# A change to a kernel

A Trainium2 kernel in raw Bass. Each change is traced through the code before it is run; then its result is given, and at the end why.

## The inputs

From the reference program:

~~~python
kernel_name = 'mk_early_fusion_d1_tok_img256_r4_c775e1'
~~~

The reference program's inputs, by name, type and shape:

~~~text
x: float32 [16, 1, 96, 96]
txt: float32 [16, 128, 64]
L0_tok_conv_w: float32 [4, 1, 2, 2]
L0_tok_conv_b: float32 [4]
L0_tok_wq: float32 [64, 64]
L0_tok_bq: float32 [64]
L0_tok_wk: float32 [64, 64]
L0_tok_bk: float32 [64]
L0_tok_wv: float32 [64, 64]
L0_tok_bv: float32 [64]
L0_tok_wo: float32 [64, 64]
L0_tok_bo: float32 [64]
L0_attn_base_phases: float32 [2048, 64]
L0_attn_Wk1: float32 [64, 64]
L0_attn_bk1: float32 [64]
L0_attn_Wk2: float32 [64, 32]
L0_attn_bk2: float32 [32]
L0_attn_Wq1: float32 [64, 64]
L0_attn_bq1: float32 [64]
L0_attn_Wq2: float32 [64, 32]
L0_attn_bq2: float32 [32]
L0_attn_Wvc: float32 [64, 64]
L0_attn_bvc: float32 [64]
L0_attn_Wvp: float32 [64, 64]
L0_attn_bvp: float32 [64]
L0_attn_Wg1: float32 [64, 16]
L0_attn_bg1: float32 [16]
L0_attn_Wg2: float32 [16, 2]
L0_attn_bg2: float32 [2]
L0_attn_ln_g: float32 [64]
L0_attn_ln_b: float32 [64]
L0_attn_Wo: float32 [64, 64]
L0_attn_bo: float32 [64]
L0_ffn_Wg: float32 [64, 8]
L0_ffn_bg: float32 [8]
L0_ffn_W1: float32 [8, 64, 256]
L0_ffn_b1: float32 [8, 256]
L0_ffn_W2: float32 [8, 256, 64]
L0_ffn_b2: float32 [8, 64]
~~~

## The kernel

This version passes the check below. Parts that the changes do not touch are left out, as marked.

~~~python
from contextlib import ExitStack
import numpy as np
import concourse.bass as bass
from concourse import mybir
F32 = mybir.dt.float32
F32R = mybir.dt.float32r
ACT = mybir.ActivationFunctionType
ALU = mybir.AluOpType
AX = mybir.AxisListType
B, IMG, D, TXT = 16, 96, 64, 128
CH = 4
PATCH = (IMG // 2) ** 2 // D
SI = CH * PATCH
SC = SI // 2
L = SI + TXT
NP = B // 2
COLS = NP * L
NWIN = COLS // 128
GW = [3, 4, 4, 4, 2]
NG = len(GW)
# ... lines 21 to 26 stand in the diff
MEND = MOFF[2] + L - 256
TAIL = L - 256
EPS = 1e-5
WARM_UP = 6
CONV = [(0, 2), (2, 4), (4, 8)]
CONV_SET = [0, 0, 1, 1, 2, 2, 2, 2]
LAST_PAIR = [(GC[g] + 128 * GW[g] - 1) // L for g in range(NG)]
# ... lines 34 to 37 left out
ROUND = 1.5 * 2.0 ** 23
PI32 = 3.1415925
COL = {}
# ... lines 41 to 43 left out
    COL[_name] = (sum(n for _, n in COL.values()), _n)
# ... lines 45 to 53 left out
BANKS = {
    "qkv": [(0, 1)] * NP, "scores": [(2 + 2 * (b % 2),) for b in range(NP)], "mix": [(7,)] * NP,
    "tok_out": [(6,)] * NP, "hidden": [(2,)] * NP, "values": [(0,)] * NP, "content": [(1,)] * NP,
    "phases": [(4,)] * NP, "memory": [(2 + 2 * (b % 2),) for b in range(NP)], "recall": [(1,)] * NP,
# ... lines 58 to 64 stand in the diff
PAIR_AT = {
    "qkv": (0, 0), "scores": (1, 1), "exps": (1, 4.7), "probs_n": (2, 0.5), "probs_t": (2, 4.5),
    "mix": (3, 3), "tok_out": (4, 4), "hidden": (9, 8), "phases": (10, 7.5), "phase_abs": (11, 0.4),
# ... lines 68 to 75 left out
FIRST_AT = {
# ... lines 77 to 80 left out
LATER_AT = {
# ... lines 82 to 85 left out
EXPERT_AT = {
# ... lines 87 to 91 left out
EXPERTS = 28
LN1_SHIFT = [0, 0, 0, 0, 0]
SHIFT = [0, 1, 1, 1, 1]
def make_plan():
    plan = []
# ... lines 97 to 100 left out
    plan += [(0.5 + t // 2, 0.01, "taps", t) for t in range(6)]
    for b in range(NP):
        plan += [(slot + b, order, stage, b) for stage, (slot, order) in PAIR_AT.items()]
# ... lines 104 to 116 stand in the diff
                 w2_d, b2_d, sel_d, out):
    with ExitStack() as ctx:
        def sb(name, shape, dt=F32):
            return ctx.enter_context(nc.sbuf_tensor(name, shape, dt))
        def sem(name):
            return ctx.enter_context(nc.semaphore(name))
# ... lines 123 to 126 left out
        ident = sb("ident", [128, 128])
# ... lines 128 to 133 left out
        w1 = sb("w1", [128, E * HID])
        w2 = sb("w2", [128, 16, 64])
        b2 = sb("b2", [16, 128])
        minus_half = sb("minus_half", [128, 8])
        phase = sb("phase", [128, 2, L])
        turns = sb("turns", [128, L])
        turn_p = sb("turn_p", [128, 2, L])
        turn_n = sb("turn_n", [128, 2, L])
        arena = sb("arena", [128, 4, 1024])
        flat = arena[:, :, :].rearrange("p a b -> p (a b)")
# ... lines 144 to 165 stand in the diff
        xn = sb("xn", [128, 2, 512])
        xn2 = sb("xn2", [128, 2, 512])
        xt = sb("xt", [128, COLS])
# ... lines 169 to 176 left out
        wo_c = sb("wo_c", [128, 128])
        bo_b = sb("bo_b", [128, 64])
        shift = sb("shift", [128, 2])
        hid = sb("hid", [128, 2, 2, L])
        trig = sb("trig", [128, 2, COLS])
        vc = sb("vc", [128, NP, 384])
        cons = trig[:, 0, :]
        ones = sb("ones", [128, 2 * L])
# ... lines 185 to 194 left out
        lg = sb("lg", [128, 8, 8])
        eq = sb("eq", [128, 8, 8])
        k1 = sb("k1", [128, 2, 8, 8])
        k2 = sb("k2", [128, 2, 8, 8])
        top = sb("top", [128, 4, 8])
# ... lines 200 to 210 stand in the diff
                                          "txt", "ident", "mask", "w1", "w2", "b2", "diag")}
        S = {n: sem(n) for n in (
# ... lines 213 to 215 left out
            "zeros", "hid_mm", "hid_sb", "vp_mm", "vp_used", "vc_mm", "vc_sb", "ph_mm", "ph_sb",
            "ph_abs", "trig_sb", "cum_sb", "pos_sb", "reduced", "base_abs", "base_trig", "base_n", "consts",
# ... lines 218 to 230 stand in the diff
            return pix[:, v, tap, PATCH * (lo - 4 * v):PATCH * (hi - 4 * v)].rearrange("p (b s) -> p b s", s=PATCH)
        def col(name, i=0, lo=0, hi=128):
            c = COL[name][0] + i
            return cols[lo:hi, c:c + 1]
# ... lines 235 to 242 left out
        def blocks(ap, width=64):
            return ap.rearrange("p (k d) -> p k d", d=width)
        def spread(ap, n, width=64):
            return ap.unsqueeze(2).to_broadcast([128, n, width])
        def over(ap, n):
            return ap.unsqueeze(1).to_broadcast([128, n, ap.shape[-1]])
        def nb(g):
            return 2 * GW[g]
        def cut(g):
            return slice(GC[g], GC[g] + 128 * GW[g])
        def added(g, e):
            return (E - 1) * g + e
        def xt_steps(g):
            return [range(w, min(w + 2, GW[g])) for w in range(0, GW[g], 2)]
        XT_DONE = [sum(len(xt_steps(k)) for k in range(g + 1)) for g in range(NG)]
# ... lines 258 to 260 left out
        def _(sp):
# ... lines 262 to 268 left out
            for h in range(2):
# ... lines 270 to 273 left out
                sp.dma_start(gate_w[r, h, :], spl_cols("gate")[r, :]).then_inc(ld["diag"], 16)
            sp.dma_start(attw[:, :], attw_d).then_inc(ld["attw"], 16)
            sp.dma_start(mask[:, 0:MOFF[2]], const_d[:, 128:128 + MOFF[2]]).then_inc(ld["mask"], 16)
            sp.dma_start(mask[128 - TAIL:128, MOFF[2]:MEND], const_d[0:TAIL, 128 + MOFF[2]:128 + MEND])\
                .then_inc(ld["mask"], 16)
            sp.dma_start(mask[0:128 - TAIL, MOFF[2]:MEND], const_d[TAIL:128, 128 + MOFF[2]:128 + MEND])\
                .then_inc(ld["mask"], 16)
# ... lines 281 to 303 stand in the diff
                        sp.dma_start(dst.rearrange("(w p) d -> p w d", p=128), src).then_inc(S["stored"], 16)
            sp.wait_ge(S["stored"], 16 * 2 * NG)
        @block.gpsimd
        def _(pool):
            steps = [0]
            def link(ins):
                steps[0] += 1
                ins.then_inc(S["pchain"], 1)
                pool.wait_ge(S["pchain"], steps[0])
            link(pool.memset(ones[:, :], 1.0))
            pool.memset(ones[:, L:L + 1], 0.0).then_inc(S["consts"], 1)
            link(pool.memset(minus_half[:, :], -0.5))
            link(pool.memset(vc_w[:, :, :], 0.0))
# ... lines 317 to 327 stand in the diff
                                   minus_half[:, 0:nb(g)], ALU.pow).then_inc(rstd_ok[kind], 1)
            for stage, i in PLAN["pool"]:
# ... lines 330 to 344 left out
                elif stage == "streams":
                    pool.wait_ge(S["cum_sb"], i + 1)
                    link(pool.tensor_tensor(cum[:, i % 2, :, :], cum[:, i % 2, :, :], turn_n[:, :, :], ALU.mult))
                    pool.tensor_tensor(h0s[:, i, :], cum[:, i % 2, 0, :], cum[:, i % 2, 1, :],
                                       ALU.add).then_inc(S["pos_sb"], 1)
                elif stage == "ln2_stats":
# ... lines 351 to 363 stand in the diff
            act.dma_start(ident[:, :], const_d[:, 0:128]).then_inc(ld["ident"], 16)
            act.dma_start(rows[:, :], rows_d).then_inc(ld["rows"], 16)
            act.dma_start(phase[:, :, :], phase_d).then_inc(ld["phase"], 16)
# ... lines 367 to 369 left out
            def first_tap(s):
                lo, hi = CONV[s]
# ... lines 372 to 376 left out
            for stage, i in PLAN["act"]:
# ... lines 378 to 475 left out
                elif stage == "route_t":
                    act.wait_ge(S["route_d"], i + 1)
                    act.activation(tl[:, i, 0:nb(i)], dl[:, i, 0:nb(i)], ACT.Tanh, scale=0.5)\
                        .then_inc(S["route_t"], 1)
                elif stage == "bias_t":
# ... lines 481 to 507 stand in the diff
            steps = [0]
            def link(ins):
                steps[0] += 1
                ins.then_inc(S["vchain"], 1)
                dve.wait_ge(S["vchain"], steps[0])
            dve.wait_ge(ld["cols"], 16)
            dve.wait_ge(ld["pix0"], 16)
            def conv_tap(s, tap):
                lo, hi = CONV[s]
# ... lines 517 to 557 left out
            def pick(n, values, one_hot, best):
                link(dve.tensor_reduce(best, values, AX.X, ALU.max))
                link(dve.tensor_tensor(eq[:, 0:n, :], values, spread(best, n, 8), ALU.is_equal))
                link(dve.tensor_tensor(eq[:, 0:n, :], eq[:, 0:n, :], over(row("rank"), n), ALU.mult))
                link(dve.tensor_reduce(top[:, 3, 0:n], eq[:, 0:n, :], AX.X, ALU.max))
                link(dve.tensor_tensor(one_hot, eq[:, 0:n, :], spread(top[:, 3, 0:n], n, 8), ALU.is_equal))
            for stage, i in PLAN["dve"]:
# ... lines 565 to 678 left out
                elif stage == "attn_out":
# ... lines 680 to 683 left out
                    dve.tensor_tensor(blocks(ns[:, i % 2, 0:n]), blocks(ps[:, bank("attn_out", i), 0:n]), spread(rstd[:, 1, i, 0:nb(i)], nb(i)),
                                      ALU.mult).then_inc(S["h1_ps"], 1)
                    dve.wait_ge(S["h1_ps"], i + 1)
                    dve.tensor_tensor(res[:, cut(i)], ns[:, i % 2, 0:n], res[:, cut(i)], ALU.add).then_inc(S["h1_sb"], 1)
                elif stage == "ln3_stats":
# ... lines 689 to 745 stand in the diff
            reader = {}
            def take(bank, read_out, count):
                if bank in reader:
                    pe.wait_ge(*reader[bank])
                reader[bank] = (S[read_out], count)
# ... lines 751 to 754 left out
            for stage, i in PLAN["pe"]:
# ... lines 756 to 817 left out
                        take(bank(stage, i, s), "xt2_sb" if second else "xt_sb", XT_DONE[i] - len(xt_steps(i)) + s + 1)
# ... lines 819 to 918 left out
                elif stage == "route":
                    pe.wait_ge(S["xt2_sb"], XT_DONE[i])
                    take(bank("route", i), "lg_sb", i + 1)
                    for w in range(GW[i]):
                        c = GC[i] + 128 * w
                        ins = pe.matmul(ps[:, bank("route", i), 16 * w:16 * w + 16], xt[:, c:c + 128], diag(gate_w),
# ... lines 925 to 932 stand in the diff
                    pe.wait_ge(S["centre"], 1)
                    pe.wait_ge(S["fold_in"], 1)
                    take(bank("fold", i), "bo_b", 1)
                    pe.matmul(ps[:, bank("fold", i), 0:128], centre[:, :], wo_g[:, :], start=True, stop=True)
                    pe.matmul(ps[:, bank("fold", i), 128:192], ln_b[:, :], attw[0:64, 128:192], start=True, stop=True)\
                        .then_inc(S["fold_mm"], 1)
                elif stage == "bias_t":
                    pe.wait_ge(ld["b2"], 16)
                    pe.wait_ge(ld["ident"], 16)
# ... lines 942 to 980 stand in the diff
def _diagonal(a):
    out = np.zeros((128, 128), np.float32)
# ... lines 983 to 985 left out
def kernel(**inputs):
# ... lines 987 to 996 left out
    col = {
# ... lines 998 to 1050 left out
~~~

## The check

Each version is built for the chip and then run in the instruction-level simulator with its race detector on. The run must end, and the outputs must be finite and agree with the reference within bounds. A version can fail by a data race, a semaphore race, a deadlock, NaN or inf, wrong values, a read of memory that it has not written, or a refusal by the build. The simulator fills memory that was never written with NaN and refuses most reads of bytes that still belong to an earlier tile. The race detector takes semaphore waits and drains, with what follows from them, as order. Queue order serves between TensorE's matmuls and transposes, except in the row-tile case below; on another engine it does not order a compute instruction's write after an earlier compute instruction's read, whatever the distance. It also counts as data races, when nothing orders them, two engines on one PSUM bank and 32-partition quadrant, reads included; two matmuls from different row tiles of one tiling mode into one bank and quadrant; and two Pool instructions in which different Q7 cores both read or both write the same 16 partitions, the cores being counted from each operand's start partition. A wait on an engine's compute instruction covers its earlier compute instructions. Most reads of SBUF or PSUM bytes last written under another tensor's name are refused, padding included.

## Change 1, to the kernel above

~~~diff
--- before.py
+++ after.py
@@ -21,6 +21,18 @@
 GC = [128 * sum(GW[:g]) for g in range(NG)]
 assert sum(GW) == NWIN
 E, HID = 8, 256
+SG = [1, 2]
+DG = [0, 3, 4]
+NS, ND = len(SG), len(DG)
+assert sorted(SG + DG) == list(range(NG)) and all(GW[g] == 4 for g in SG)
+TILE = 512
+CAP = 256 * 4 * NS
+NU = ((2 * CAP + E * (TILE - 1)) // TILE + 1) // 2
+SLOTS = E * CAP + (2 * NU - 2 * CAP // TILE) * TILE
+WROW = HID + 132
+STEPS = [("dense", e) for e in range(E)] + [("unit", u) for u in range(NU)]
+STEPS += [("dense", d) for d in range(E, E * ND)]
+STEP_OF = {name: n for n, name in enumerate(STEPS)}
 MCH = [(m, min(128, L - m)) for m in range(0, L, 128)]
 CHUNK = [(0, 0), (128, 128), (L - 128, 256)]
 MOFF = [0, L, 2 * L - 128]
@@ -58,7 +70,8 @@
     "h0_t": [(6,)] * NG, "xn_t": [(7, 6)] * NG, "mix_gate": [(6,)] * NG, "combine": [(6, 7)] * NG,
     "norm_s": [(6,)] * NG, "attn_out": [(7,)] * NG, "xn2_t": [(7, 6)] * NG, "route": [(6,)] * NG,
     "weights_t": [(6,)] * NG, "finish": [(7,)] * NG, "bias_t": [(6,)], "fold": [(7,)],
-    "expert": [(0, 2)] * (NG * E), "expert_out": [(4 + i % 2,) for i in range(NG * E)],
+    "expert": [(0, 2)] * len(STEPS), "expert_out": [(4 + i % 2,) for i in range(len(STEPS))],
+    "rank": [(6,)] * NS, "unit_t": [(7,)] * NU, "unit_b": [(6,)] * NU,
 }
 def bank(stage, i, k=0):
     return BANKS[stage][i][k]
@@ -104,13 +117,22 @@
     plan += [(slot, order, "trig", b) for b, (slot, order) in enumerate(TRIG_AT)]
     for g in range(NG):
         plan += [(slot + LAST_PAIR[g] + LN1_SHIFT[g], order, stage, g) for stage, (slot, order) in LN1_AT.items()]
-        start = EXPERTS + E * g
-        steps = FIRST_AT if g == 0 else LATER_AT
-        plan += [(slot + start + SHIFT[g], order, stage, g) for stage, (slot, order) in steps.items()]
-        for e in range(E):
-            plan += [(slot + start + e, order, stage, E * g + e) for stage, (slot, order) in EXPERT_AT.items()]
-        plan += [(start + SHIFT[g] - 2, 10.2, "wide", g), (start + E + 1, 10.7, "finish", g),
-                 (start + E + 1, 10.8, "store", g)]
+        plan += [(28 + LAST_PAIR[g] + slot / 8, order, stage, g) for stage, (slot, order) in FIRST_AT.items()
+                 if stage != "weights_t"]
+        if g in SG:
+            plan += [(28.2 + LAST_PAIR[g], 1, "rank", SG.index(g)), (28.2 + LAST_PAIR[g], 2, "scatter", SG.index(g))]
+        else:
+            plan += [(30 + LAST_PAIR[g], 11, "weights_t", g), (61.5 if g == DG[2] else 30 + LAST_PAIR[g], 12, "wide", g)]
+    for n, (kind, d) in enumerate(STEPS):
+        t = 45 + n
+        plan += [(t, 4, "expert", n), (t + 1, 5, "expert_out", n)]
+        if kind == "unit":
+            plan += [(t - 2, 1, "load", d), (t - 1, 1, "unit_t", d), (t + 2, 3, "unit_b", d), (t + 2, 4, "ystore", d)]
+        elif d % E == E - 1:
+            plan += [(t + 1, 6, "finish", DG[d // E]), (t + 1, 7, "store", DG[d // E])]
+    plan.append((44, 0, "tiles", 0))
+    for k in range(NS):
+        plan += [(60 + 2 * k, 1, "gather", k), (61 + 2 * k, 2, "merge", k), (61 + 2 * k, 3, "store", SG[k])]
     return [(stage, i) for _, _, stage, i in sorted(plan)]
 PLAN = {name: make_plan() for name in ("sp", "pool", "act", "dve", "pe")}
 def fusion_block(nc, x_a, x_b, cols_d, tokw_d, phase_d, rows_d, attw_d, spl_d, txt_d, const_d, w1_d,
@@ -144,22 +166,30 @@
         hidden_e = arena
         pix = flat[:, 0:1152].rearrange("p (v t b s) -> p v t (b s)", v=2, t=4, b=4)
         table = sb("table", [128, 1])
+        nought = flat[:, 2048:3072]
         centre, wo_g = flat[:, 1152:1280], flat[:, 1280:1408]
         ln_b = flat[0:64, 1408:1536]
-        featf = sb("feat", [128, NP, SI])
+        early = sb("early", [128, 5632])
+        def part(lo, *shape):
+            n = int(np.prod(shape))
+            names = "abcd"[:len(shape)]
+            sizes = {names[k]: shape[k] for k in range(1, len(shape))}
+            return early[:, lo:lo + n].rearrange(f"p ({' '.join(names)}) -> p {' '.join(names)}", **sizes)
+        featf = part(0, NP, SI)
         feat = featf[:, :, :].rearrange("p b (c s) -> p b c s", c=CH)
-        qs = sb("qs", [128, 3, SI])
-        ks = sb("ks", [128, 3, SI])
+        qs, ks = part(1152, 3, SI), part(1584, 3, SI)
         y = sb("y", [128, 2, 2, L])
         cum = sb("cum", [128, 2, 2, L])
-        vs = sb("vs", [128, 4, 256])
-        probs = sb("probs", [128, 2, 4, SI])
-        probs_t = sb("probs_t", [128, 2, 2, 2 * SI])
+        vs = part(2016, 4, 256)
+        probs, probs_t = part(3040, 2, 4, SI), part(4192, 2, 2, 2 * SI)
         mem = sb("mem", [128, 2, 2, MEND])
         negmax = sb("negmax", [128, 2, 4])
         rsum = sb("rsum", [128, 2, 4])
         rinv = sb("rinv", [128, 2, 4])
-        mixed = sb("mixed", [128, 2, SI])
+        mixed = part(5344, 2, SI)
+        xs = part(0, 3, 4, 128)
+        wu = part(1536, 3, 2, WROW)
+        xg = part(1536 + 6 * WROW, 2, TILE)
         h0s = sb("h0s", [128, NP, L])
         h0f = h0s[:, :, :].rearrange("p b l -> p (b l)")
         res = sb("res", [128, NWIN * 128])
@@ -200,11 +230,47 @@
         dl = sb("dl", [128, NG, 8])
         tl = sb("tl", [128, NG, 8])
         wsp = sb("wsp", [128, 4, 16])
+        picks = sb("picks", [128, NS, 2, 8, E])
+        chosen = sb("chosen", [128, NS, 64])
+        before = sb("before", [128, 128])
+        home = sb("home", [128, E])
+        home_2 = sb("home_2", [128, E])
+        tile_no = sb("tile_no", [128, 2 * NU])
+        keep = sb("keep", [128, E, 9])
+        upto = sb("upto", [128, NS, E, 9])
+        rank = sb("rank", [128, 8, 8])
+        at = sb("at", [128, 2, 8, 8])
+        slot = sb("slot", [128, NS, 2, 8], mybir.dt.uint32)
+        share = sb("share", [128, NS, 2, 8])
+        row_f = sb("row_f", [128, NS, 2, 8])
+        y_row = sb("y_row", [128, NS, 2, 8], mybir.dt.uint32)
+        lead = sb("lead", [128, E])
+        odds = sb("odds", [128, 2, 8])
+        gaps = sb("gaps", [128, NS, 2, 8])
+        tiles = sb("tiles", [128, E])
+        jump = sb("jump", [128, E])
+        ends = sb("ends", [128, E])
+        past = turns[:, 0:2 * NU * E].rearrange("p (t e) -> p t e", e=E)
+        moved = phase[:, 0, 0:2 * NU * E].rearrange("p (t e) -> p t e", e=E)
+        gap_of = phase[:, 1, 0:128 * NS].rearrange("p (r e) -> p r e", e=E)
+        owner = sb("owner", [128, 2 * NU])
+        moves = sb("moves", [128, 2 * NU])
+        where = sb("where", [128, NU, 4], mybir.dt.int32)
+        back = vc[:, :, :].rearrange("p b c -> p (b c)")[:, 0:1024 * NS].rearrange("p (g j c) -> p g j c", g=NS, j=2)
+        x_slots = nc.dram_tensor("x_slots", [SLOTS, 64], F32, kind="Internal").ap()
+        y_slots = nc.dram_tensor("y_slots", [2 * NU * TILE, 64], F32, kind="Internal").ap()
+        w_of = nc.dram_tensor("w_of", [E, 128, WROW], F32, kind="Internal").ap()
         wt = sb("wt", [64, 2, 128])
         scaled = sb("scaled", [128, 2, 512])
         acc = sb("acc", [128, 2, 512])
-        b2_col = sb("b2_col", [128, E])
-        wide = sb("wide", [128, 2, E, 512])
+        b2_col = sb("b2_col", [128, E, 2])
+        wide_1 = sb("wide_1", [128, E, 128 * GW[DG[1]]])
+        wide_m = sb("wide_m", [128, E * 128 * max(GW[DG[0]], GW[DG[2]])])
+        wide_0 = wide_m[:, 0:E * 128 * GW[DG[0]]].rearrange("p (e c) -> p e c", e=E)
+        wide_2 = wide_m[:, 0:E * 128 * GW[DG[2]]].rearrange("p (e c) -> p e c", e=E)
+        wide = [wide_0, wide_1, wide_2]
+        yt = wide_m[:, 0:2 * TILE].rearrange("p (n c) -> p n c", n=2)
+        ys = wide_m[:, 2 * TILE:4 * TILE].rearrange("p (n c) -> p n c", n=2)
         rows_of = [nc.dram_tensor(f"rows_of{g}", [16, 128 * GW[g]], F32, kind="Internal").ap() for g in range(NG)]
         ps = ctx.enter_context(nc.psum_tensor("ps", [128, 8, 512], F32))
         ld = {n: sem("ld_" + n) for n in ("pix0", "pix1", "pix2", "cols", "tokw", "phase", "rows", "attw", "spl",
@@ -218,13 +284,18 @@
             "mem_mm", "mem_sb", "rec_mm", "rec_sb", "comb_mm", "comb_sb", "ns_mm", "ns_sb",
             "ao_mm", "h1_ps", "h1_sb", "lg_mm", "route_d", "route_t", "route_w", "wt_mm", "wt_sb", "b2_mm", "b2_sb",
             "e1_mm", "gelu", "e2_mm", "scaled_sb", "acc_sb", "stored",
-            "tap0", "rows_out", "centre", "fold_in", "fold_mm", "wo_c", "bo_b", "shift",
+            "tap0", "rows_out", "chosen", "rk_mm", "ranks", "slots", "where", "w_of", "y_rows", "nought",
+            "clear", "ut_mm", "xg_sb", "yt_sb", "ub_mm", "ys_sb", "merged", "centre", "fold_in", "fold_mm", "wo_c", "bo_b", "shift",
             "fin_mm", "out_sb", "vchain", "pchain", "lg_sb")}
         wide_ld = [sem(f"wide_ld{q}") for q in range(E // 2)]
         var_ok = [sem(f"var{k}") for k in range(3)]
         centred = [sem(f"centred{k}") for k in range(3)]
         rstd_ok = [sem(f"rstd{k}") for k in range(3)]
         xn_ok = [sem(f"xn{k}") for k in range(3)]
+        y_st = [sem(f"y_st{k}") for k in range(2)]
+        scat = [sem(f"scat{k}") for k in range(NS)]
+        gath = [sem(f"gath{k}") for k in range(NS)]
+        unit_ld = [sem(f"unit_ld{k}") for k in range(3)]
         def pixels(s, tap):
             lo, hi = CONV[s]
             v = lo // 4
@@ -281,23 +352,64 @@
             sp.dma_start(w1[:, :], w1_d).then_inc(ld["w1"], 16)
             sp.dma_start(w2[:, :, :], w2_d).then_inc(ld["w2"], 16)
             sp.dma_start(b2[:, :], b2_d[0:16, :]).then_inc(ld["b2"], 16)
+            table_of = w_of.rearrange("e p c -> p e c")
+            b1 = COL["b1"][0]
+            sp.dma_start(table_of[:, :, 0:HID], w1_d.rearrange("p (e c) -> p e c", e=E)).then_inc(S["w_of"], 16)
+            sp.dma_start(table_of[:, :, HID:HID + 128], w2_d.rearrange("p (e c) d -> p e (c d)", e=E))\
+                .then_inc(S["w_of"], 16)
+            sp.dma_start(table_of[:, :, HID + 128:HID + 130], cols_d[:, b1:b1 + 2 * E].rearrange("p (e c) -> p e c", e=E))\
+                .then_inc(S["w_of"], 16)
+            sp.wait_ge(S["nought"], 1)
+            sp.dma_start(x_slots.rearrange("(p r) d -> p (r d)", p=128).rearrange("p (n c) -> p n c", c=1024),
+                         nought.unsqueeze(1).to_broadcast([128, SLOTS // 2048, 1024])).then_inc(S["clear"], 16)
             for stage, i in PLAN["sp"]:
-                if stage == "wide":
-                    n = 128 * GW[i]
-                    sp.wait_ge(S["wt_sb"], i + 1)
+                if stage == "bias_t":
+                    sp.wait_ge(S["b2_sb"], 1)
+                    sp.dma_start(table_of[:, :, HID + 130:HID + 132], b2_col[:, :, :]).then_inc(S["w_of"], 16)
+                elif stage == "load":
+                    if i == 0:
+                        sp.wait_ge(S["w_of"], 16 * 4)
+                        sp.wait_ge(S["tok_mm"], NP)
+                        sp.wait_ge(S["where"], 1)
+                        for k in range(NS):
+                            sp.wait_ge(scat[k], 16 * 16)
+                    if i >= 3:
+                        sp.wait_ge(S["yt_sb"], i - 2)
+                    for h in range(2):
+                        first = sp.value_load(where[0:1, i, h:h + 1], min_val=0, max_val=SLOTS - TILE)
+                        e = sp.value_load(where[0:1, i, 2 + h:3 + h], min_val=0, max_val=E - 1)
+                        sp.dma_start(xs[:, i % 3, :, 64 * h:64 * h + 64], x_slots[bass.ds(first, TILE), :]
+                                     .rearrange("(c p) d -> p c d", p=128)).then_inc(unit_ld[i % 3], 16)
+                        sp.dma_start(wu[:, i % 3, h, :], w_of[bass.ds(e, 1), :, :].rearrange("a p d -> p (a d)"))\
+                            .then_inc(unit_ld[i % 3], 16)
+                elif stage == "ystore":
+                    sp.wait_ge(S["ys_sb"], i + 1)
+                    for h in range(2):
+                        first = TILE * (2 * i + h)
+                        sp.dma_start(y_slots[first:first + TILE, :].rearrange("(c p) d -> p c d", p=128),
+                                     ys[:, i % 2, :].rearrange("p (c h d) -> p c h d", h=2, d=64)[:, :, h, :])\
+                            .then_inc(y_st[i % 2], 16)
+                elif stage == "wide":
+                    n, k = 128 * GW[i], DG.index(i)
+                    sp.wait_ge(S["wt_sb"], k + 1)
                     for w in range(GW[i]):
-                        sp.dma_start(rows_of[i][:, 128 * w:128 * w + 128], wt[16 * w:16 * w + 16, i % 2, :])\
+                        sp.dma_start(rows_of[i][:, 128 * w:128 * w + 128], wt[16 * w:16 * w + 16, k % 2, :])\
                             .then_inc(S["rows_out"], 16)
-                    if i >= 2:
-                        sp.wait_ge(S["scaled_sb"], E * (i - 1))
-                    sp.wait_ge(S["rows_out"], 16 * sum(GW[:i + 1]))
+                    if k == 2:
+                        sp.wait_ge(S["scaled_sb"], E)
+                        for n_ in range(2):
+                            sp.wait_ge(y_st[n_], 32 * ((NU + 1 - n_) // 2))
+                    sp.wait_ge(S["rows_out"], 16 * sum(GW[g] for g in DG[:k + 1]))
                     for q in range(E // 2):
                         for h in range(2):
                             src = rows_of[i][8 * h + 2 * q:8 * h + 2 * q + 2, :].unsqueeze(0).to_broadcast([64, 2, n])
-                            sp.dma_start(wide[64 * h:64 * h + 64, i % 2, 2 * q:2 * q + 2, 0:n], src)\
+                            sp.dma_start(wide[k][64 * h:64 * h + 64, 2 * q:2 * q + 2, :], src)\
                                 .then_inc(wide_ld[q], 16)
                 elif stage == "store":
-                    sp.wait_ge(S["out_sb"], i + 1)
+                    if i in SG:
+                        sp.wait_ge(S["merged"], SG.index(i) + 1)
+                    else:
+                        sp.wait_ge(S["out_sb"], DG.index(i) + 1)
                     for h in range(2):
                         dst = out[COLS * h + GC[i]:COLS * h + GC[i] + 128 * GW[i], :]
                         src = res[:, cut(i)].rearrange("p (w h d) -> p w h d", h=2, d=64)[:, :, h, :]
@@ -317,11 +429,22 @@
             link(pool.memset(g1_w[:, :, :], 0.0))
             link(pool.memset(wsp[:, :, :], 0.0))
             pool.memset(gate_w[:, :, :], 0.0).then_inc(S["zeros"], 1)
+            pool.memset(nought, 0.0).then_inc(S["nought"], 1)
             link(pool.memset(centre[:, :], 0.0))
             pool.memset(centre[0:64, 0:64], -1.0 / 64)
             link(pool.memset(centre[64:128, 64:128], -1.0 / 64))
             pool.wait_ge(ld["ident"], 16)
             pool.tensor_tensor(centre[:, :], centre[:, :], ident[:, :], ALU.add).then_inc(S["centre"], 1)
+            link(pool.iota(home[:, :], [[CAP, E]], base=0, channel_multiplier=0,
+                           allow_small_or_imprecise_dtypes=True))
+            link(pool.iota(home_2[:, :], [[2 * CAP, E]], base=1 - TILE, channel_multiplier=0,
+                           allow_small_or_imprecise_dtypes=True))
+            link(pool.iota(tile_no[:, :], [[1, 2 * NU]], base=0, channel_multiplier=0,
+                           allow_small_or_imprecise_dtypes=True))
+            link(pool.memset(keep[:, :, :], 1.0))
+            link(pool.memset(keep[:, :, 0:1], 0.0))
+            link(pool.affine_select(before[:, :], ones[:, 0:128], [[1, 128]], ALU.is_gt, 0.0, base=0,
+                                    channel_multiplier=-1))
             def root(kind, g):
                 pool.wait_ge(var_ok[kind], g + 1)
                 pool.tensor_tensor(rstd[:, kind, g, 0:nb(g)], vare[:, kind, g, 0:nb(g)],
@@ -351,13 +474,34 @@
                     root(1, i)
                 elif stage == "ln3_stats":
                     root(2, i)
-                elif stage == "expert_out" and i % E > 0:
-                    g, e = divmod(i, E)
-                    pool.wait_ge(S["scaled_sb"], i + 1)
+                elif stage == "expert_out" and STEPS[i][0] == "dense" and STEPS[i][1] % E > 0:
+                    d = STEPS[i][1]
+                    k, e = divmod(d, E)
+                    n = 128 * GW[DG[k]]
+                    pool.wait_ge(S["scaled_sb"], d + 1)
                     if e >= 2:
-                        pool.wait_ge(S["acc_sb"], added(g, e - 1))
-                    pool.tensor_tensor(acc[:, g % 2, 0:128 * GW[g]], acc[:, g % 2, 0:128 * GW[g]],
-                                       scaled[:, i % 2, 0:128 * GW[g]], ALU.add).then_inc(S["acc_sb"], 1)
+                        pool.wait_ge(S["acc_sb"], added(k, e - 1))
+                    pool.tensor_tensor(acc[:, k % 2, 0:n], acc[:, k % 2, 0:n], scaled[:, d % 2, 0:n], ALU.add)\
+                        .then_inc(S["acc_sb"], 1)
+                elif stage == "scatter":
+                    if i == 0:
+                        pool.wait_ge(S["clear"], 16)
+                    pool.wait_ge(S["slots"], i + 1)
+                    pool.wait_ge(xn_ok[2], SG[i] + 1)
+                    for k in range(8):
+                        for j in range(2):
+                            pool.indirect_dma_start(x_slots, bass.IndirectOffsetOnAxis(ap=slot[:, i, j, k:k + 1], axis=0),
+                                                    xn2[:, SG[i] % 2, 64 * k:64 * k + 64], None).then_inc(scat[i], 16)
+                elif stage == "gather":
+                    pool.wait_ge(S["y_rows"], 1)
+                    for k in range(2):
+                        pool.wait_ge(y_st[k], 32 * ((NU + 1 - k) // 2))
+                    pool.wait_ge(S["rec_mm"], NP)
+                    for k in range(8):
+                        for j in range(2):
+                            pool.indirect_dma_start(back[:, i, j, 64 * k:64 * k + 64], None, y_slots,
+                                                    bass.IndirectOffsetOnAxis(ap=y_row[:, i, j, k:k + 1], axis=0))\
+                                .then_inc(gath[i], 16)
         @block.scalar
         def _(act):
             act.dma_start(cols[:, :], cols_d).then_inc(ld["cols"], 16)
@@ -481,27 +625,45 @@
                     act.wait_ge(S["b2_mm"], 1)
                     for h in range(2):
                         r = slice(64 * h, 64 * h + 64)
-                        ins = act.activation(b2_col[r, :], ps[r, bank("bias_t", i), E * h:E * h + E], ACT.Copy)
+                        ins = act.activation(b2_col[r, :, :], ps[r, bank("bias_t", i), E * h:E * h + E].unsqueeze(2)
+                                             .to_broadcast([64, E, 2]), ACT.Copy)
                     ins.then_inc(S["b2_sb"], 1)
                 elif stage == "weights_t":
-                    act.wait_ge(S["wt_mm"], i + 1)
+                    k = DG.index(i)
+                    act.wait_ge(S["wt_mm"], k + 1)
+                    if k >= 2:
+                        act.wait_ge(S["rows_out"], 16 * sum(GW[g] for g in DG[:k - 1]))
+                    act.activation(wt[:, k % 2, :], ps[0:64, bank("weights_t", i), 0:128], ACT.Copy)\
+                        .then_inc(S["wt_sb"], 1)
+                elif stage == "unit_t":
+                    act.wait_ge(S["ut_mm"], i + 1)
                     if i >= 2:
-                        act.wait_ge(S["rows_out"], 16 * sum(GW[:i - 1]))
-                    act.activation(wt[:, i % 2, :], ps[0:64, bank("weights_t", i), 0:128], ACT.Copy)\
-                        .then_inc(S["wt_sb"], 1)
+                        act.wait_ge(S["e1_mm"], 2 * STEP_OF["unit", i - 2] + 2)
+                    act.activation(xg[:, i % 2, :], ps[:, bank("unit_t", i), 0:TILE], ACT.Copy).then_inc(S["xg_sb"], 1)
+                elif stage == "expert" and STEPS[i][0] == "unit":
+                    u = STEPS[i][1]
+                    for j in range(2):
+                        k = 2 * i + j
+                        act.wait_ge(S["e1_mm"], k + 1)
+                        act.wait_ge(S["e2_mm"], i - 1)
+                        for h in range(2):
+                            ins = act.activation(hidden_e[:, k % 4, TILE * h:TILE * h + TILE], ps[:, bank("expert", i, j) + h, 0:TILE],
+                                                 ACT.Gelu, bias=wu[:, u % 3, h, HID + 128 + j:HID + 129 + j])
+                        ins.then_inc(S["gelu"], 1)
                 elif stage == "expert":
-                    g = i // E
-                    n = 128 * GW[g]
+                    d = STEPS[i][1]
+                    n = 128 * GW[DG[d // E]]
                     if i == 0:
                         act.wait_ge(S["conv"], 36)
                         act.wait_ge(S["fold_mm"], 1)
+                        act.wait_ge(S["clear"], 16)
                     for j in range(2):
                         k = 2 * i + j
                         act.wait_ge(S["e1_mm"], k + 1)
                         if i >= 2:
                             act.wait_ge(S["e2_mm"], i - 1)
                         act.activation(hidden_e[:, k % 4, 0:2 * n].rearrange("p (h t) -> p h t", h=2),
-                                       ps[:, bank("expert", i, j):bank("expert", i, j) + 2, 0:n], ACT.Gelu, bias=col("b1", 2 * (i % E) + j))\
+                                       ps[:, bank("expert", i, j):bank("expert", i, j) + 2, 0:n], ACT.Gelu, bias=col("b1", 2 * (d % E) + j))\
                             .then_inc(S["gelu"], 1)
         @block.vector
         def _(dve):
@@ -689,57 +851,139 @@
                     dve.wait_ge(S["h1_sb"], i + 1)
                     if i >= 2:
                         dve.wait_ge(S["xt2_mm"], XT_DONE[i - 2])
+                    if i - 2 in SG:
+                        dve.wait_ge(scat[SG.index(i - 2)], 16 * 16)
                     moments(2, i, res[:, cut(i)], xn2[:, i % 2, :])
                 elif stage == "ln3_norm":
                     normalise(2, i, xn2[:, i % 2, :]).then_inc(xn_ok[2], 1)
                 elif stage == "route":
                     n = nb(i)
                     dve.wait_ge(S["lg_mm"], i + 1)
-                    if i >= 2:
-                        dve.wait_ge(S["route_w"], i - 1)
+                    if i in SG:
+                        one, two = picks[:, SG.index(i), 0, :, :], picks[:, SG.index(i), 1, :, :]
+                    else:
+                        k = DG.index(i)
+                        one, two = k1[:, k % 2, 0:n, :], k2[:, k % 2, 0:n, :]
+                        if k >= 2:
+                            dve.wait_ge(S["route_w"], k - 1)
                     dve.tensor_tensor(lg[:, 0:n, :], blocks(ps[:, bank("route", i), 0:8 * n], 8), over(row("bg"), n), ALU.add)\
                         .then_inc(S["lg_sb"], 1)
                     dve.wait_ge(S["lg_sb"], i + 1)
-                    pick(n, lg[:, 0:n, :], k1[:, i % 2, 0:n, :], top[:, 0, 0:n])
-                    link(dve.scalar_tensor_tensor(out=lg[:, 0:n, :], in0=k1[:, i % 2, 0:n, :], scalar=-3.0e38,
+                    pick(n, lg[:, 0:n, :], one, top[:, 0, 0:n])
+                    link(dve.scalar_tensor_tensor(out=lg[:, 0:n, :], in0=one, scalar=-3.0e38,
                                                   in1=lg[:, 0:n, :], op0=ALU.mult, op1=ALU.add))
-                    pick(n, lg[:, 0:n, :], k2[:, i % 2, 0:n, :], top[:, 1, 0:n])
+                    pick(n, lg[:, 0:n, :], two, top[:, 1, 0:n])
                     dve.tensor_tensor(dl[:, i, 0:n], top[:, 0, 0:n], top[:, 1, 0:n], ALU.subtract)\
                         .then_inc(S["route_d"], 1)
+                    if i in SG:
+                        dve.tensor_tensor(chosen[:, SG.index(i), :].rearrange("p (k e) -> p k e", e=E), one, two,
+                                          ALU.add).then_inc(S["chosen"], 1)
+                elif stage == "rank":
+                    dve.wait_ge(S["rk_mm"], i + 1)
+                    b0 = bank("rank", i)
+                    link(dve.tensor_tensor_scan(upto[:, i, :, :].rearrange("p e k -> p (e k)"),
+                                                keep[:, :, :].rearrange("p e k -> p (e k)"), ps[:, b0, 64:136], 0.0,
+                                                ALU.mult, ALU.add))
+                    dve.tensor_tensor(rank[:, :, :], blocks(ps[:, b0, 0:64], E),
+                                      upto[:, i, :, 0:8].rearrange("p e k -> p k e"), ALU.add).then_inc(S["ranks"], 1)
+                    dve.wait_ge(S["ranks"], i + 1)
+                    link(dve.tensor_tensor(at[:, :, :, :], picks[:, i, :, :, :],
+                                           rank[:, :, :].unsqueeze(1).to_broadcast([128, 2, 8, 8]), ALU.mult))
+                    link(dve.tensor_reduce(row_f[:, i, :, :], at[:, :, :, :], AX.X, ALU.add))
+                    dve.tensor_copy(slot[:, i, :, :], row_f[:, i, :, :]).then_inc(S["slots"], 1)
+                elif stage == "tiles":
+                    dve.wait_ge(S["ranks"], NS)
+                    dve.wait_ge(S["slots"], NS)
+                    dve.wait_ge(S["base_n"], 1)
+                    last = upto[:, NS - 1, :, 8]
+                    link(dve.scalar_tensor_tensor(out=ends[:, :], in0=last, scalar=2.0, in1=home_2[:, :],
+                                                  op0=ALU.mult, op1=ALU.subtract))
+                    link(dve.tensor_scalar(ends[:, :], ends[:, :], 0.5 / TILE, ROUND, ALU.mult, ALU.add))
+                    link(dve.tensor_scalar(tiles[:, :], ends[:, :], ROUND, None, ALU.subtract))
+                    dve.tensor_scalar(jump[:, :], tiles[:, :], -float(TILE), float(CAP), ALU.mult, ALU.add)
+                    link(dve.tensor_tensor_scan(ends[:, :], ones[:, 0:E], tiles[:, :], 0.0, ALU.mult, ALU.add))
+                    link(dve.tensor_tensor(past, over(ends[:, :], 2 * NU), spread(tile_no[:, :], 2 * NU, E),
+                                           ALU.is_le))
+                    dve.tensor_reduce(owner[:, :], past, AX.X, ALU.add)
+                    link(dve.tensor_tensor(moved, past, over(jump[:, :], 2 * NU), ALU.mult))
+                    link(dve.tensor_reduce(moves[:, :], moved, AX.X, ALU.add))
+                    dve.tensor_scalar(where[:, :, 2:4], owner[:, :].rearrange("p (u h) -> p u h", h=2), float(E - 1),
+                                      None, ALU.min)
+                    dve.tensor_tensor(lead[:, :], ends[:, :], tiles[:, :], ALU.subtract)
+                    dve.scalar_tensor_tensor(out=where[:, :, 0:2],
+                                             in0=tile_no[:, :].rearrange("p (u h) -> p u h", h=2),
+                                             scalar=float(TILE), in1=moves[:, :].rearrange("p (u h) -> p u h", h=2),
+                                             op0=ALU.mult, op1=ALU.add).then_inc(S["where"], 1)
+                    dve.wait_ge(S["where"], 1)
+                    link(dve.scalar_tensor_tensor(out=lead[:, :], in0=lead[:, :], scalar=float(TILE), in1=home[:, :],
+                                                  op0=ALU.mult, op1=ALU.subtract))
+                    link(dve.tensor_tensor(gap_of, picks[:, :, :, :, :].rearrange("p g j k e -> p (g j k) e"),
+                                           over(lead[:, :], 16 * NS), ALU.mult))
+                    link(dve.tensor_reduce(gaps[:, :, :, :].rearrange("p g j k -> p (g j k)"), gap_of, AX.X, ALU.add))
+                    dve.tensor_tensor(y_row[:, :, :, :], row_f[:, :, :, :], gaps[:, :, :, :], ALU.add)\
+                        .then_inc(S["y_rows"], 1)
+                elif stage == "merge":
+                    dve.wait_ge(gath[i], 16 * 16)
+                    both = back[:, i, :, :].rearrange("p j (k d) -> p (j k) d", d=64)
+                    link(dve.tensor_tensor(both, both, spread(share[:, i, :, :].rearrange("p j k -> p (j k)"), 16), ALU.mult))
+                    link(dve.tensor_tensor(back[:, i, 0, :], back[:, i, 0, :], back[:, i, 1, :], ALU.add))
+                    dve.tensor_tensor(res[:, cut(SG[i])], res[:, cut(SG[i])], back[:, i, 0, :], ALU.add)\
+                        .then_inc(S["merged"], 1)
+                elif stage == "route_t" and i in SG:
+                    dve.wait_ge(S["route_t"], i + 1)
+                    dve.tensor_scalar(share[:, SG.index(i), 0, :], tl[:, i, :], 0.5, 0.5, ALU.mult, ALU.add)
+                    link(dve.tensor_scalar(share[:, SG.index(i), 1, :], tl[:, i, :], -0.5, 0.5, ALU.mult, ALU.add))
                 elif stage == "route_t":
-                    n = nb(i)
+                    n, k = nb(i), DG.index(i)
+                    one, two = k1[:, k % 2, 0:n, :], k2[:, k % 2, 0:n, :]
                     dve.wait_ge(S["route_t"], i + 1)
-                    dve.tensor_scalar(top[:, 0, 0:n], tl[:, i, 0:n], 0.5, 0.5, ALU.mult, ALU.add)
-                    link(dve.tensor_scalar(top[:, 1, 0:n], tl[:, i, 0:n], -0.5, 0.5, ALU.mult, ALU.add))
-                    dve.tensor_tensor(k1[:, i % 2, 0:n, :], k1[:, i % 2, 0:n, :], spread(top[:, 0, 0:n], n, 8), ALU.mult)
-                    link(dve.tensor_tensor(k2[:, i % 2, 0:n, :], k2[:, i % 2, 0:n, :], spread(top[:, 1, 0:n], n, 8), ALU.mult))
-                    if i >= 1:
-                        dve.wait_ge(S["wt_mm"], i)
+                    dve.tensor_scalar(odds[:, 0, 0:n], tl[:, i, 0:n], 0.5, 0.5, ALU.mult, ALU.add)
+                    link(dve.tensor_scalar(odds[:, 1, 0:n], tl[:, i, 0:n], -0.5, 0.5, ALU.mult, ALU.add))
+                    dve.tensor_tensor(one, one, spread(odds[:, 0, 0:n], n, 8), ALU.mult)
+                    link(dve.tensor_tensor(two, two, spread(odds[:, 1, 0:n], n, 8), ALU.mult))
+                    if k >= 1:
+                        dve.wait_ge(S["wt_mm"], k)
                     dve.tensor_tensor(wsp[:, 0:GW[i], :].rearrange("p w (h e) -> p w h e", h=2),
-                                      k1[:, i % 2, 0:n, :].rearrange("p (w h) e -> p w h e", h=2),
-                                      k2[:, i % 2, 0:n, :].rearrange("p (w h) e -> p w h e", h=2), ALU.add)\
-                        .then_inc(S["route_w"], 1)
+                                      one.rearrange("p (w h) e -> p w h e", h=2),
+                                      two.rearrange("p (w h) e -> p w h e", h=2), ALU.add).then_inc(S["route_w"], 1)
+                elif stage == "unit_b":
+                    dve.wait_ge(S["ub_mm"], i + 1)
+                    if i >= 2:
+                        dve.wait_ge(y_st[i % 2], 32 * (i // 2))
+                    dve.tensor_copy(ys[:, i % 2, :], ps[:, bank("unit_b", i), 0:TILE]).then_inc(S["ys_sb"], 1)
+                elif stage == "expert_out" and STEPS[i][0] == "unit":
+                    u = STEPS[i][1]
+                    dve.wait_ge(S["e2_mm"], i + 1)
+                    if u == 0:
+                        dve.wait_ge(S["scaled_sb"], E)
+                    if u >= 2:
+                        dve.wait_ge(S["ub_mm"], u - 1)
+                    for h in range(2):
+                        r = slice(64 * h, 64 * h + 64)
+                        ins = dve.tensor_scalar(yt[r, u % 2, :], ps[r, bank("expert_out", i), 0:TILE],
+                                                wu[r, u % 3, h, HID + 130:HID + 131], None, ALU.add)
+                    ins.then_inc(S["yt_sb"], 1)
                 elif stage == "expert_out":
-                    g, e = divmod(i, E)
-                    n = 64 * nb(g)
+                    d = STEPS[i][1]
+                    k, e = divmod(d, E)
+                    n = 128 * GW[DG[k]]
                     dve.wait_ge(S["e2_mm"], i + 1)
-                    dve.wait_ge(wide_ld[e // 2], 32 * (g + 1))
+                    dve.wait_ge(wide_ld[e // 2], 32 * (k + 1))
                     if i == 0:
                         dve.wait_ge(S["b2_sb"], 1)
                     if e == 0:
-                        if g >= 2:
-                            dve.wait_ge(S["fin_mm"], g - 1)
-                        total = acc[:, g % 2, 0:n]
+                        if k >= 2:
+                            dve.wait_ge(S["fin_mm"], k - 1)
+                        total = acc[:, k % 2, 0:n]
                     else:
-                        if i >= 3:
-                            dve.wait_ge(S["acc_sb"], added(g, max(e - 2, 0)))
-                        total = scaled[:, i % 2, 0:n]
-                    dve.scalar_tensor_tensor(out=total, in0=ps[:, bank("expert_out", i), 0:n], scalar=b2_col[:, e:e + 1],
-                                             in1=wide[:, g % 2, e, 0:n], op0=ALU.add, op1=ALU.mult)\
-                        .then_inc(S["scaled_sb"], 1)
+                        if d >= 3:
+                            dve.wait_ge(S["acc_sb"], added(k, max(e - 2, 0)))
+                        total = scaled[:, d % 2, 0:n]
+                    dve.scalar_tensor_tensor(out=total, in0=ps[:, bank("expert_out", i), 0:n], scalar=b2_col[:, e, 0:1],
+                                             in1=wide[k][:, e, :], op0=ALU.add, op1=ALU.mult).then_inc(S["scaled_sb"], 1)
                 elif stage == "finish":
                     n = 64 * nb(i)
-                    dve.wait_ge(S["fin_mm"], i + 1)
+                    dve.wait_ge(S["fin_mm"], DG.index(i) + 1)
                     dve.tensor_tensor(res[:, cut(i)], ps[:, bank("finish", i), 0:n], res[:, cut(i)], ALU.add).then_inc(S["out_sb"], 1)
         @block.tensor
         def _(pe):
@@ -925,8 +1169,8 @@
                                         start=True, stop=True)
                     ins.then_inc(S["lg_mm"], 1)
                 elif stage == "weights_t":
-                    pe.wait_ge(S["route_w"], i + 1)
-                    take(bank("weights_t", i), "wt_sb", i + 1)
+                    pe.wait_ge(S["route_w"], DG.index(i) + 1)
+                    take(bank("weights_t", i), "wt_sb", DG.index(i) + 1)
                     pe.transpose(ps[0:64, bank("weights_t", i), 0:128], wsp[:, :, :].rearrange("p w k -> p (w k)"), ident[:, :])\
                         .then_inc(S["wt_mm"], 1)
                 elif stage == "fold":
@@ -942,39 +1186,79 @@
                     take(bank("bias_t", i), "b2_sb", 1)
                     pe.transpose(ps[:, bank("bias_t", i), 0:16], b2[:, :], ident[0:16, 0:16]).then_inc(S["b2_mm"], 1)
                 elif stage == "finish":
-                    pe.wait_ge(S["acc_sb"], added(i, E - 1))
-                    take(bank("finish", i), "out_sb", i + 1)
+                    k = DG.index(i)
+                    pe.wait_ge(S["acc_sb"], added(k, E - 1))
+                    take(bank("finish", i), "out_sb", k + 1)
                     for w in range(GW[i]):
-                        ins = pe.transpose(ps[:, bank("finish", i), 128 * w:128 * w + 128], acc[:, i % 2, 128 * w:128 * w + 128],
+                        ins = pe.transpose(ps[:, bank("finish", i), 128 * w:128 * w + 128], acc[:, k % 2, 128 * w:128 * w + 128],
                                            ident[:, :])
                     ins.then_inc(S["fin_mm"], 1)
+                elif stage == "rank":
+                    pe.wait_ge(S["chosen"], i + 1)
+                    if i >= 1:
+                        pe.wait_ge(S["ranks"], i)
+                    take(bank("rank", i), "ranks", i + 1)
+                    m, b0 = chosen[:, i, :], bank("rank", i)
+                    pe.matmul(ps[:, b0, 0:64], before[:, :], m, start=True, stop=True)
+                    area = ps[:, b0, 64:136].rearrange("p (e k) -> p k e", k=9)
+                    pe.matmul(area[:, 1:9, :], ones[:, 0:128], m.rearrange("p (k e) -> p k e", e=E), start=True, stop=True)
+                    pe.matmul(area[:, 0, :], ident[:, :], home[:, :] if i == 0 else upto[:, i - 1, :, 8],
+                              start=True, stop=True).then_inc(S["rk_mm"], 1)
+                elif stage == "unit_t":
+                    pe.wait_ge(unit_ld[i % 3], 64 * (i // 3 + 1))
+                    take(bank("unit_t", i), "xg_sb", i + 1)
+                    for c in range(4):
+                        ins = pe.transpose(ps[:, bank("unit_t", i), 128 * c:128 * c + 128], xs[:, i % 3, c, :], ident[:, :])
+                    ins.then_inc(S["ut_mm"], 1)
+                elif stage == "unit_b":
+                    pe.wait_ge(S["yt_sb"], i + 1)
+                    take(bank("unit_b", i), "ys_sb", i + 1)
+                    for c in range(4):
+                        ins = pe.transpose(ps[:, bank("unit_b", i), 128 * c:128 * c + 128], yt[:, i % 2, 128 * c:128 * c + 128],
+                                           ident[:, :])
+                    ins.then_inc(S["ub_mm"], 1)
                 elif stage == "expert":
-                    g = i // E
-                    n = 128 * GW[g]
-                    if i == 0:
-                        pe.wait_ge(ld["w1"], 16)
-                    pe.wait_ge(S["xt2_sb"], XT_DONE[g])
+                    kind, d = STEPS[i]
+                    if kind == "unit":
+                        n = TILE
+                        pe.wait_ge(S["xg_sb"], d + 1)
+                    else:
+                        g = DG[d // E]
+                        n = 128 * GW[g]
+                        if d == 0:
+                            pe.wait_ge(ld["w1"], 16)
+                        pe.wait_ge(S["xt2_sb"], XT_DONE[g])
                     for j in range(2):
                         take(bank("expert", i, j), "gelu", 2 * i + j + 1)
                         take(bank("expert", i, j) + 1, "gelu", 2 * i + j + 1)
-                        c = 128 * (2 * (i % E) + j)
+                        c = 128 * (2 * (d % E) + j)
                         for h in range(2):
                             r = slice(64 * h, 64 * h + 64)
-                            ins = pe.matmul(ps[:, bank("expert", i, j) + h, 0:n], w1[r, c:c + 128], xt[r, GC[g]:GC[g] + n],
-                                            start=True, stop=True)
+                            if kind == "unit":
+                                w, x = wu[r, d % 3, h, 128 * j:128 * j + 128], xg[r, d % 2, :]
+                            else:
+                                w, x = w1[r, c:c + 128], xt[r, GC[g]:GC[g] + n]
+                            ins = pe.matmul(ps[:, bank("expert", i, j) + h, 0:n], w, x, start=True, stop=True)
                         ins.then_inc(S["e1_mm"], 1)
                 elif stage == "expert_out":
-                    g = i // E
-                    n = 128 * GW[g]
+                    kind, d = STEPS[i]
                     pe.wait_ge(S["gelu"], 2 * i + 2)
-                    take(bank("expert_out", i), "scaled_sb", i + 1)
-                    if i == 0:
-                        pe.wait_ge(ld["w2"], 16)
+                    if kind == "unit":
+                        n = TILE
+                        take(bank("expert_out", i), "yt_sb", d + 1)
+                    else:
+                        n = 128 * GW[DG[d // E]]
+                        take(bank("expert_out", i), "scaled_sb", d + 1)
+                        if d == 0:
+                            pe.wait_ge(ld["w2"], 16)
                     for j in range(2):
                         for h in range(2):
-                            ins = pe.matmul(ps[64 * h:64 * h + 64, bank("expert_out", i), 0:n], w2[:, 2 * (i % E) + j, :],
-                                            hidden_e[:, (2 * i + j) % 4, n * h:n * h + n],
-                                            start=(j == 0), stop=(j == 1))
+                            if kind == "unit":
+                                w = wu[:, d % 3, h, HID + 64 * j:HID + 64 * j + 64]
+                            else:
+                                w = w2[:, 2 * (d % E) + j, :]
+                            ins = pe.matmul(ps[64 * h:64 * h + 64, bank("expert_out", i), 0:n], w,
+                                            hidden_e[:, (2 * i + j) % 4, n * h:n * h + n], start=(j == 0), stop=(j == 1))
                     ins.then_inc(S["e2_mm"], 1)
 def _stack(a):
     return np.concatenate([a, a], axis=0)
~~~

### Trace

**Step 1. The hunks in order.**
- Constants: SG=[1,2], DG=[0,3,4], TILE, CAP, NU, SLOTS, WROW, STEPS.
- BANKS: `expert` and `expert_out` are resized; `rank` and `unit_b` use bank 6, `unit_t` bank 7.
- `make_plan`: new times for the routing, dense, unit, load, ystore, wide, gather, merge and store stages.
- Buffers: `early` replaces seven tensors and also holds xs, wu and xg. `nought` lies in the arena, and `back`, `past`, `moved` and `gap_of` lie in vc, turns and phase. `wide_m` is shared with yt and ys. Three DRAM tables are added.
- Semaphores: chosen, ranks, slots, where, w_of, clear, y_st, scat, gath, unit_ld and others.
- SP: the w_of fills, the clear, load, ystore, wide and store.
- Pool: constants, scatter and gather.
- ACT: weights_t, unit_t and expert.
- DVE: route, rank, tiles, merge, unit_b and expert_out.
- PE: rank, unit_t, unit_b, expert and expert_out.

**Step 2. Constants.** PATCH = 36, SI = 144, L = 272, COLS = 2176. CAP = 256·4·2 = 2048. NU = ((4096 + 4088)//512 + 1)//2 = (15 + 1)//2 = 8. SLOTS = 16384 + (16 − 8)·512 = 20480, and 20480/2048 = 10 repeats of 1024 fill x_slots. STEPS has dense 0..7 at n = 0..7, units 0..7 at n = 8..15, and dense 8..23 at n = 16..31.

**Step 3. Do the carved views fit?** The old sizes sum to 1152+432+432+1024+1152+1152+288 = 5632, the size of `early`. xs ends at 1536, wu at 1536+2328 = 3864, and xg at 4888. yt and ys end at 2048 of 3072 in wide_m. back takes 2048 of 3072 in vc. The views fit. Wide shrinks by 4096 bytes and the small tables add about 4.9 KB, so net growth is under 1 KiB; the total cannot be formed from the printed lines.

**Step 4. Is the clear safe?** `pool.memset(nought, 0.0)` increments `nought`, and SP waits on that before the clear DMA. The arena's columns 2048..3071 are hidden_e slot 2. ACT's first expert has `act.wait_ge(S["clear"], 16)`, which closes the overwrite. The scatter also waits on `clear`.

**Step 5. Does the ranking arithmetic hold?** `before` keeps ones where column − partition > 0, so the product counts earlier tokens. With keep = 0 at k = 0, the scan restarts from the base for each expert. One token never picks an expert twice, so each expert has at most 2048 rows, which is CAP. For tiles, 2·last − home_2 = 2c + 511; times 1/1024 and rounded, this gives 0 for c = 0, 1 for c = 512 and 2 for c = 513, the ceiling. For a tile past the end, the largest start is 16384 + 7·512 = 19968 = SLOTS − TILE. This agrees with `max_val`.

**Step 6. Is xn2 held for the scatter?** Groups 3 and 4 reuse the halves of groups 1 and 2. `if i - 2 in SG: dve.wait_ge(scat[...], 16 * 16)` covers all 16 indirect DMAs. LAST_PAIR is 1, 3, 5, 7, 7, so scatter 0 is planned at 31.2, while group 3's stages sit around 35. No circle is visible there; FIRST_AT is left out.

**Step 7. The unit ring.** Load i ≥ 3 waits `S["yt_sb"] >= i - 2`, so unit i−3 has finished with xs and wu. Load 3 sits at 54, and yt of unit 0 is planned at 54, order 5, on DVE. Nothing on DVE before that needs load 3. The ring of three closes. The other early readers end at `tok_mm` as far as the printed lines show; any later reader of feat would be in lines left out.

**Step 8. Times of the last units.** t = 45 + n. Unit 6 is n = 14, t = 59; unit 7 is n = 15, t = 60. `expert_out` for unit 7 is (61, 5). `unit_b` and `ystore` for unit 6 are (61, 3) and (61, 4); for unit 7 they are (62, 3) and (62, 4).

**Step 9. When do gather and merge come?** The loop over NS plans gather 0 at (60, 1), merge 0 at (61, 2), store SG[0] at (61, 3), gather 1 at (62, 1), merge 1 at (63, 2). Can gather 0 complete while DVE stands at merge 0? Pool's gather waits:
`pool.wait_ge(y_st[k], 32 * ((NU + 1 - k) // 2))`
For k = 0 this is 32·(9//2) = 128; for k = 1 it is 32·(8//2) = 128. Each ystore raises its semaphore by 2·16 = 32, so 128 requires units 0, 2, 4, 6 on y_st[0] and 1, 3, 5, 7 on y_st[1]. Gather 0 therefore requires the stores of units 6 and 7.

**Step 10. Follow DVE.** Every engine walks the same sorted list. DVE reaches (61, 2), merge 0, and executes `dve.wait_ge(gath[i], 16 * 16)`. Only gather 0 increments gath[0]. Behind this wait on DVE stand unit_b 6 at (61, 3), which increments `ys_sb`, and expert_out of unit 7 at (61, 5). SP's ystore 6 needs `ys_sb >= 7`, which only DVE's unit_b 6 supplies. y_st[0] thus stops at 96 and y_st[1] at 96. Pool never leaves gather 0, gath[0] stays at 0, and DVE never leaves merge 0. The circle is DVE merge 0 → Pool gather 0 → SP ystore 6 → DVE unit_b 6. No increment comes from elsewhere.

**Step 11. Does SP also close a circle?** SP meets store SG[0] at (61, 3), with `sp.wait_ge(S["merged"], 1)`, ahead of ystore 6 at (61, 4). Merged needs merge 0, which needs that ystore. This is a second circle. The wide of group 4 at 61.5 waits `y_st[1] >= 128`, while ystore 7, which supplies the last 32, stands at 62 on the same SP queue. This is a third circle, on one queue alone. Could the sort place these differently? The first tuple fields are numbers (61, 61.5, 62) and ties go by order, so it cannot.

**Step 12. Remaining places.** PE rank writes disjoint columns 0:64 and 64:136 of bank 6 with start=True each; the Trainium skill's PSUM page says first_mm clears bits and not data, so earlier columns survive. The scan and the rank add each take one PSUM input. The unit matmuls of the two row halves go to banks b and b+1, so no two row tiles share a bank. Pool touches no PSUM in the new code.

**Step 13. Weighing.** No earlier fault was found in the printed lines; the hidden reads of feat and the SBUF total remain possible but unsupported. The circle in steps 9 to 11 holds on every schedule, since it depends only on program order and exact semaphore counts. The forecast is a hang: DVE at merge 0, Pool at gather 0 and SP at the store of group 1 wait on each other for ever.

Verdict before the run: it deadlocks (chance of passing: 3 in 100).

### Result

The version deadlocked.

~~~text
DeadlockException: Deadlock detected!
simulate(): machine quiescent with 8 timeline(s) still parked — deadlock:
  Core 0: DVE waits for PL, PL waits for SP, SP waits for DVE.
  Core 0: DVE is stuck at I-2611 (TensorTensor, kernel.py:928): gath0 (Sem236) is 0 and must be >= 256. PL I-872 (DMACopy, kernel.py:502) would add 16, but comes 2 instructions after I-869, where PL is stuck; 15 more instructions would add to it.
  Core 0: PL is stuck at I-869 (EventSemaphore, just before kernel.py:502): y_st0 (Sem232) is 96 and must be >= 128. SP I-591 (DMACopy, kernel.py:389) would add 16, but comes 2 instructions after I-588, where SP is stuck; 1 more instruction would add to it.
  Core 0: SP is stuck at I-588 (DMACopy, kernel.py:416): merged (Sem204) is 0 and must be >= 1. DVE I-2615 (TensorTensor, kernel.py:930) would add 1, but comes 2 instructions after I-2611, where DVE is stuck; 1 more instruction would add to it.
  Core 0: ACT is stuck at I-1516 (EventSemaphore, just before kernel.py:665): e1_mm (Sem182) is 34 and must be >= 35. PE I-3920 (Matmult, kernel.py:1241) would add 1, but comes 7 instructions after I-3911, where PE is stuck; 29 more instructions would add to it.
  Core 0: PE is stuck at I-3911 (EventSemaphore, just before kernel.py:1217): yt_sb (Sem201) is 7 and must be >= 8. DVE I-2622 (TensorScalarPtr, kernel.py:963) would add 1, but comes 7 instructions after I-2611, where DVE is stuck.
~~~

## Trying a fix

Steps 9 to 11 found it. DVE I-2611 is merge 0 (`gath0` 0 of 256), PL I-869 gather 0 (`y_st0` 96 of 128), and SP I-588 the store awaiting `merged`. Merge, store and the 61.5 wide must follow ystore 7 at (62, 4). Separately, waits on `wide_ld` are added between successive fills.

~~~diff
--- before.py
+++ after.py
@@ -123,5 +123,5 @@
             plan += [(28.2 + LAST_PAIR[g], 1, "rank", SG.index(g)), (28.2 + LAST_PAIR[g], 2, "scatter", SG.index(g))]
         else:
-            plan += [(30 + LAST_PAIR[g], 11, "weights_t", g), (61.5 if g == DG[2] else 30 + LAST_PAIR[g], 12, "wide", g)]
+            plan += [(30 + LAST_PAIR[g], 11, "weights_t", g), (62.5 if g == DG[2] else 30 + LAST_PAIR[g], 12, "wide", g)]
     for n, (kind, d) in enumerate(STEPS):
         t = 45 + n
@@ -133,5 +133,5 @@
     plan.append((44, 0, "tiles", 0))
     for k in range(NS):
-        plan += [(60 + 2 * k, 1, "gather", k), (61 + 2 * k, 2, "merge", k), (61 + 2 * k, 3, "store", SG[k])]
+        plan += [(63 + 2 * k, 1, "gather", k), (64 + 2 * k, 2, "merge", k), (64 + 2 * k, 3, "store", SG[k])]
     return [(stage, i) for _, _, stage, i in sorted(plan)]
 PLAN = {name: make_plan() for name in ("sp", "pool", "act", "dve", "pe")}
@@ -401,4 +401,7 @@
                             sp.wait_ge(y_st[n_], 32 * ((NU + 1 - n_) // 2))
                     sp.wait_ge(S["rows_out"], 16 * sum(GW[g] for g in DG[:k + 1]))
+                    if k >= 1:
+                        for q in range(E // 2):
+                            sp.wait_ge(wide_ld[q], 32 * k)
                     for q in range(E // 2):
                         for h in range(2):
~~~

Unit_b 7 and ystore 7 now precede the wide at 62.5, gather 0 at 63 and merge 0 at 64, so every `y_st` increment can arrive. The wide still precedes its first use at 70. Each later wide waits for earlier `wide_ld` counts already issued on SP, so no circle arises. No space is added. The gather, merge and last dense steps have not run before; wrong values or a race there remain the risk. Chance of passing: 77 in 100.

The patched version passed the check.

The run confirms that the new plan ends with right values; the patched version was not run on a chip. Moving the stages cures the deadlock. The second fill stands at 37 and DVE's first wait for 32 at 46; change 1's run passed both without the new waits and reported no semaphore race. "Merge, store and the 61.5 wide must follow ystore 7" is too strong for merge: on DVE it need only follow `unit_b` 7 at (62, 3). Pool's gather could have stayed where it was.

## Why change 1 failed

The rule comes from the code: an in-order queue cannot reach an increment that stands behind its own wait, nor one that another queue can supply only after that wait. Before the change each `finish` waited for the sums of its own group, and its store for that `finish`; the new gather 0 waits for the stores of all units. A chip would hang too. The debugging page of the Trainium skill lists unsatisfiable semaphore waits as a usual cause of hangs.

The trace in hindsight. Steps 9 to 11 decided it, and the message bears out the circle through DVE, Pool and SP, with SP stopped at the store as step 11 reads it. Recounted: 8 units, 20480 slots, 5632 columns, 832 bytes of growth. Step 11's third circle, the `wide` at 61.5, was not run to; the patched version lacks it, with `wide` at 62.5. Steps 3, 6 and 7 rested in part on left-out lines: the SBUF total, FIRST_AT and later readers of `feat`. The build settled the space in step 3, and the pass of the patched version shows no fault from the other two. Step 13 names no fault in the printed lines besides the circle, but the trace did not examine the counts of `wide_ld`.

To carry over. When stages are placed by numbers in one plan shared by all engines, list for each semaphore wait the plan position of its last increment and check that no engine meets the wait ahead of work that leads to that increment.
